# A change to a kernel

A Trainium2 kernel in raw Bass. Each change is traced through the code before it is run; then its result is given, and at the end why.

## The inputs

The reference program's inputs, by name, type and shape:

~~~text
x: float32 [8, 2048, 128]
adj: float32 [8, 2048, 2048]
L0_gnn_W: float32 [128, 128]
L0_gnn_b: float32 [128]
L1_gnn_WQ: float32 [128, 128]
L1_gnn_WK: float32 [128, 128]
L1_gnn_p: float32 [128]
L2_gnn_weight: float32 [128, 128]
L2_gnn_bias: float32 [128]
L3_gnn_W: float32 [128, 128]
L3_gnn_b: float32 [128]
~~~

## The kernel

This version passes the check below. Parts that the changes do not touch are left out, as marked.

~~~python
import concourse.bass as bass
from concourse import mybir
from contextlib import ExitStack
import numpy as np
F32 = mybir.dt.float32
F16 = mybir.dt.float16
BF16 = mybir.dt.bfloat16
I32 = mybir.dt.int32
ALU = mybir.AluOpType
ACT = mybir.ActivationFunctionType
AX = mybir.AxisListType
P = 128
BANK = 512
QUAD = 32
EPS = 1e-5
NEG_INF = -1e22
# ... lines 17 to 22 stand in the diff
    B, N, D = x.shape
    T = N // P
    CHUNKS = N // BANK
    PER = BANK // P
    STEPS = T // PER
    GROUPS = QUAD
    assert D == P and T % 2 == 0
    N_ACT = 12
    KIND = ["D"] * GROUPS
    for a in range(N_ACT):
        KIND[(a * GROUPS + GROUPS - 2) // N_ACT] = "A"
    N_OF = {k: KIND.count(k) for k in "AD"}
    RANK = [KIND[:g].count(KIND[g]) for g in range(GROUPS)]
    assert N_OF["A"] == N_ACT
    RING = 2
    assert N_OF["A"] % RING == 0 and N_OF["D"] % RING == 0
    TURN_ADJ = 2 * T
    TURN_PROJ = STEPS // 2
    TURN_ATT = 2 * T
    TURN_PER = TURN_ADJ + TURN_PROJ * 4 + TURN_ATT
    ACC_HALF = STEPS // 2
    ACC_PER = [8 * ACC_HALF + T, 8 * ACC_HALF]
    adj_turned = nc.dram_tensor("adj_turned", (B * T, P, N), F32, kind="Internal").ap()
    with ExitStack() as ctx:
        def sb(name, shape, dt=F32):
            return ctx.enter_context(nc.sbuf_tensor(name, shape, dt))
        def sem(name):
            return ctx.enter_context(nc.semaphore(name))
        big = sb("big", [P, T, N])
        ring = {"D": big[:, 0:4 * RING, :], "A": big[:, 4 * RING:8 * RING, :]}
        assert 8 * RING <= T
        xin = sb("xin", [P, T, D])
        xatt = sb("xatt", [P, T, D])
        supp = sb("supp", [P, T, D])
        q_f32 = sb("q_f32", [P, N])
        q_pair = sb("q_pair", [P, N])
# ... lines 59 to 64 stand in the diff
        x_turned = sb("x_turned", [P, 2, BANK])
        agg = sb("agg", [P, PER, D])
        pre = sb("pre", [P, PER, D])
        ident = sb("ident", [P, P])
        w_raw = sb("w_raw", [P, P])
        w_sb = {n: sb("w_" + n, [P, P]) for n in ("l0", "q", "k", "l2", "l3")}
        bias = {n: sb("bias_" + n, [P, P]) for n in ("l0", "l2", "l3")}
        p_col = sb("p_col", [P, 1])
        p_abs = sb("p_abs", [P, 1])
        p_sign = sb("p_sign", [P, 1])
        sign_window = sb("sign_window", [P, 2 * QUAD - 1])
        unit_window = sb("unit_window", [P, 2 * QUAD - 1], BF16)
        minus_half = sb("minus_half", [P, T])
# ... lines 78 to 84 stand in the diff
        deg_sum = sb("deg_sum", [P, 3, T])
        dis = sb("dis", [P, 3, T])
        stats = sb("stats", [P, PER, 6])
# ... lines 88 to 99 stand in the diff
        row_sum = sb("row_sum", [P, 1])
        row_inv = sb("row_inv", [P, 1])
        att_pre = sb("att_pre", [P, D])
        att_stats = sb("att_stats", [P, 6])
        att_mom = sb("att_mom", [P, 2])
        att_var = sb("att_var", [P, 1])
        att_rstd = sb("att_rstd", [P, 1])
        score = ctx.enter_context(nc.psum_tensor("score", [P, CHUNKS, BANK], F32))
        turn = [ctx.enter_context(nc.psum_tensor(f"turn{i}", [P, BANK], F32)) for i in range(2)]
        acc = [ctx.enter_context(nc.psum_tensor(f"acc{i}", [P, BANK], F32)) for i in range(2)]
        w0_loaded = sem("w0_loaded")
        weights_loaded = sem("weights_loaded")
        wait_carried = sem("wait_carried")
        ident_cleared = sem("ident_cleared")
        ident_ready = sem("ident_ready")
# ... lines 115 to 128 stand in the diff
        acc_free = [sem(f"acc{k}_free") for k in range(2)]
        tile_stored = sem("tile_stored")
        tiles_back = [sem(f"tiles_back{s}") for s in range(STEPS)]
        degree_step = sem("degree_step")
        degrees_ready = sem("degrees_ready")
        roots_ready = sem("roots_ready")
        residual_biased = sem("residual_biased")
        pre_ready = sem("pre_ready")
        stats_ready = sem("stats_ready")
        moments_ready = sem("moments_ready")
        variance_ready = sem("variance_ready")
# ... lines 140 to 147 stand in the diff
        rows_ready = {"D": sem("vector_rows_ready"), "A": sem("scalar_rows_ready")}
        rows_used = {"D": sem("vector_rows_used"), "A": sem("scalar_rows_used")}
        scores_read = sem("scores_read")
        mask_loaded = sem("mask_loaded")
        mask_ready = sem("mask_ready")
        bank_scored = sem("bank_scored")
        row_max_ready = sem("row_max_ready")
        neg_max_ready = sem("neg_max_ready")
        exp_ready = sem("exp_ready")
        row_inv_ready = sem("row_inv_ready")
        att_stats_ready = sem("att_stats_ready")
# ... lines 159 to 161 left out
        att_output = sem("att_output")
        block = ctx.enter_context(nc.Block())
        AHEAD = 1
        GRAPH = 3
        LI = {"layer0": 0, "layer2": 1, "layer3": 2}
        def turn_use(b, stage, i=0):
            at = {"adj": 0, "proj0": TURN_ADJ, "qk": TURN_ADJ + TURN_PROJ,
                  "att": TURN_ADJ + 2 * TURN_PROJ, "proj2": TURN_ADJ + 2 * TURN_PROJ + TURN_ATT,
                  "proj3": TURN_ADJ + 3 * TURN_PROJ + TURN_ATT}[stage]
            return b * TURN_PER + i + at
        def acc_use(b, stage, k, i=0):
            h, a = ACC_HALF, T if k == 0 else 0
            at = {"proj0": 0, "layer0": h, "qk": 2 * h, "att": 4 * h, "proj2": 4 * h + a,
                  "layer2": 5 * h + a, "proj3": 6 * h + a, "layer3": 7 * h + a}[stage]
            return b * ACC_PER[k] + i + at
        def scored(blocks):
            return blocks * N_OF[KIND[-1]] + RING
        def step_of(b, stage, s):
            return b * (GRAPH * STEPS) + (LI[stage] * STEPS + s)
        def settle(engine):
            engine.sem_inc(wait_carried, 1)
        TURN_AT = {4 + 4 * c: c for c in range(CHUNKS)}
# ... lines 184 to 189 stand in the diff
            block_of(b, 0, False)
            with engine.Fori(1, T) as t:
                block_of(b, t, True)
            tail(b)
        @block.sync
        def _(sp):
            sp.dma_start(w_raw[:], w0).then_inc(w0_loaded, 16)
            for n, v in (("q", wq), ("k", wk), ("l2", w2), ("l3", w3)):
                sp.dma_start(w_sb[n][:], v).then_inc(weights_loaded, 16)
            sp.dma_start(p_col[:], p.rearrange("(d a) -> d a", a=1)).then_inc(weights_loaded, 16)
            for n, v in (("l0", b0), ("l2", b2), ("l3", b3)):
                sp.dma_start(bias[n][:], v.rearrange("(a d) -> a d", a=1).broadcast_to([P, D])) \
# ... lines 202 to 207 stand in the diff
                with sp.Fori(0, T) as t:
                    sp.dma_start(xin[:, bass.ds(t, 1), :].rearrange("p a f -> p (a f)"), nodes[b * T + t]) \
                        .then_inc(xin_loaded, 16)
                sp.wait_ge(rows_used[KIND[-1]], scored(b * T))
                for i in range(RAW):
                    sp.dma_start(raw[i][:], rows[b * T + i]).then_inc(raw_loaded[i], 16)
            def store_tiles(b, h):
                for i in range(RAW):
                    for k in range(2):
                        sp.wait_ge(turn_free[k], turn_use(b, "adj", h * (2 * RAW) + (2 * i + 2)) + AHEAD)
                    settle(sp)
                    sp.dma_start(adj_turned[b * T + h * RAW + i], big[:, bass.ds(h * RAW + i, 1), :]) \
                        .then_inc(tile_stored, 16)
            def next_rows(b, h, i):
                sp.wait_ge(turn_full[1], turn_use(b, "adj", h * (2 * RAW) + (2 * (i - RAW) + 2)))
                settle(sp)
                sp.wait_ge(raw_abs_summed, b * T + h * RAW + (i - RAW + 1))
                sp.wait_ge(raw_summed, b * T + h * RAW + (i - RAW + 1))
                settle(sp)
                sp.dma_start(raw[i][:], rows[b * T + h * RAW + i]).then_inc(raw_loaded[i], 16)
            def store_output(b, s):
                sp.wait_ge(layer_output, step_of(b, "layer3", s) + 1)
                sp.dma_start(out[b, s * BANK:(s + 1) * BANK, :].rearrange("(t p) f -> p t f", p=P),
                             xatt[:, s * PER:(s + 1) * PER, :]).then_inc(out_stored, 16)
            def masks_and_tiles(b):
                with sp.Fori(0, T) as t:
                    sp.wait_ge(turn_full[1], turn_use(b, "att", t * 2))
                    sp.dma_start(att[:], rows[b * T + t]).then_inc(mask_loaded, 16)
                sp.wait_ge(tile_stored, b * (16 * T) + 16 * T)
                sp.wait_ge(rows_used[KIND[-1]], scored(b * T + T))
                settle(sp)
# ... lines 239 to 244 stand in the diff
                    next_rows(0, h, i)
                store_tiles(0, h - 1)
# ... lines 247 to 252 stand in the diff
                        next_rows(b + 1, h, i)
                    store_output(b, h - 1)
                    next_rows(b + 1, h, RAW - 1)
                    store_tiles(b + 1, h - 1)
                store_output(b, STEPS - 1)
                store_tiles(b + 1, T // RAW - 1)
            masks_and_tiles(B - 1)
            for s in range(STEPS):
                store_output(B - 1, s)
            sp.wait_ge(out_stored, B * STEPS * 16 + AHEAD)
        @block.gpsimd
        def _(pool):
            pool.memset(ident[:], 0.0).then_inc(ident_cleared, 1)
            pool.wait_ge(ident_cleared, 1)
# ... lines 267 to 272 stand in the diff
                    pool.wait_ge(turn_full[k], turn_use(b, proj, TURN_PROJ))
                for s in range(STEPS):
                    for j in range(PER):
                        t = s * PER + j
                        ins = pool.tensor_tensor(xs[:, t, :], xs[:, t, :], bias[name][:], ALU.add)
                    ins.then_inc(residual_biased, 1)
                for s in range(STEPS):
                    w = step_of(b, stage, s) + 1
                    pool.wait_ge(moments_ready, w)
                    settle(pool)
# ... lines 283 to 292 stand in the diff
                pool.tensor_scalar(att_var[:], att_mom[:, 1:2], EPS, None, ALU.add).then_inc(att_variance_ready, 1)
# ... lines 294 to 308 stand in the diff
            if k == 0:
                return nc.vector.tensor_copy(dst, turn[0][:])
            return nc.scalar.activation(dst, turn[1][:], ACT.Copy)
        def turn_tiles(eng, k, b, h, i):
            for j, c in enumerate((k, k + 2)):
                eng.wait_ge(turn_full[k], turn_use(b, "adj", h * (2 * RAW) + (2 * i + j + 1)))
                copy_turn(k, big[:, bass.ds(h * RAW + i, 1), c * BANK:(c + 1) * BANK].rearrange("p a n -> p (a n)")) \
                    .then_inc(turn_free[k], 1)
        def scale_support(k, b, li, s):
            for j in range(PER):
                t = s * PER + j
                dst, src, by = supp[:, t, :], acc[k][:, j * P:(j + 1) * P], dis[:, li, t:t + 1]
                if k == 0:
                    ins = nc.vector.tensor_scalar(dst, src, by, None, ALU.mult)
                else:
                    ins = nc.scalar.activation(dst, src, ACT.Copy, scale=by)
            ins.then_inc(acc_free[k], 1)
        def project(eng, k, b, proj, li, free_waits):
            for j in range(STEPS // 2):
                eng.wait_ge(turn_full[k], turn_use(b, proj, j + 1))
                copy_turn(k, x_turned[:, k, :]).then_inc(turn_free[k], 1)
                if j == 0:
                    free_waits()
                eng.wait_ge(acc_full[k], acc_use(b, proj, k, j + 1))
                scale_support(k, b, li, 2 * j + k)
        @block.scalar
        def _(act):
            act.wait_ge(weights_loaded, 16 * 8)
# ... lines 337 to 344 stand in the diff
            def exponentials(n):
                act.wait_ge(neg_max_ready, n)
                nc.scalar.activation(att[:], att[:], ACT.Exp, bias=neg_max[:], accum_out=row_sum[:]).then_inc(exp_ready, 1)
            def copy_weights(b, t, c):
                k = c % 2
                act.wait_ge(turn_full[k], turn_use(b, "att", t * 2 + (c // 2 + 1)))
                nc.scalar.activation(att_turned[:, k, :], turn[k][:], ACT.Copy).then_inc(turn_free[k], 1)
            def att_block(b, t, before):
                n = b * T + t
                for g in range(GROUPS):
                    if before and g == EXP_AT:
# ... lines 356 to 358 left out
                    if KIND[g] == "A":
                        act.wait_ge(rows_used["A"], n * N_OF["A"] + (RANK[g] + 1))
                        for u in range(P // QUAD):
                            ins = nc.scalar.activation(ring["A"][:, RANK[g] % RING * 4 + u, :], q_f32[:], ACT.Relu,
                                                       bias=k_f32[:, bass.ds(t * P + (QUAD * u + g), 1)])
                        ins.then_inc(rows_ready["A"], 1)
            def att_tail(b):
                exponentials(b * T + T)
                for c in (1, 3):
                    copy_weights(b, T - 1, c)
            def turn_block(b, h, i):
                act.wait_ge(raw_loaded[i], b * (16 * T // RAW) + h * 16 + 16)
# ... lines 371 to 376 stand in the diff
                for g in range(STEPS):
                    if g < 2:
                        act.wait_ge(turn_full[1], turn_use(b, "qk", g + 1))
# ... lines 380 to 393 stand in the diff
                project(act, 1, b, "proj3", 2, lambda: act.wait_ge(layer_output, step_of(b, "layer3", 0)))
                if more:
                    for t in range(T):
                        turn_block(b + 1, t // RAW, t % RAW)
                act.wait_ge(acc_full[1], acc_use(b, "layer3", 1, ACC_HALF))
            with act.Fori(0, T // RAW) as h:
                for i in range(RAW):
                    turn_block(0, h, i)
            with act.Fori(0, B - 1) as b:
                batch(b, True)
            batch(B - 1, False)
        @block.vector
# ... lines 406 to 415 stand in the diff
                    dve.wait_ge(acc_free[1], acc_use(b, stage, 1) + AHEAD)
                k = s % 2
                w = step_of(b, stage, s) + 1
                left = acc_use(b, stage, k, s // 2 + 1)
                dve.wait_ge(acc_full[k], left)
                src = acc[k][:].rearrange("p (j f) -> p j f", j=PER)
                if stage != "layer3":
                    nc.vector.tensor_tensor(agg[:], src, supp[:, s * PER:(s + 1) * PER, :], ALU.add) \
                        .then_inc(acc_free[k], 1)
                    dve.wait_ge(acc_free[k], left + AHEAD)
                    src = agg
                dve.wait_ge(residual_biased, w)
                for j in range(PER):
                    t = s * PER + j
                    ins = nc.vector.scalar_tensor_tensor(out=pre[:, j, :], in0=src[:, j, :],
                                                         scalar=dis[:, li, t:t + 1], in1=xs[:, t, :],
                                                         op0=ALU.mult, op1=ALU.add)
                if stage == "layer3":
                    ins.then_inc(acc_free[k], 1)
                    dve.wait_ge(acc_free[k], left + AHEAD)
                else:
                    ins.then_inc(pre_ready, 1)
                    dve.wait_ge(pre_ready, b * (2 * STEPS) + (li * STEPS + s + 1))
                for j in range(PER):
                    ins = nc.vector.bn_stats(stats[:, j, :], pre[:, j, :])
                ins.then_inc(stats_ready, 1)
                dve.wait_ge(stats_ready, w)
                settle(dve)
                for j in range(PER):
                    ins = nc.vector.bn_aggr(moments[:, j, :], stats[:, j, :])
                ins.then_inc(moments_ready, 1)
                dve.wait_ge(rstd_ready, w)
                for j in range(PER):
                    ins = nc.vector.tensor_scalar(xs[:, s * PER + j, :], pre[:, j, :], moments[:, j, 0:1],
                                                  rstd[:, j:j + 1], ALU.subtract, ALU.mult)
                ins.then_inc(layer_output, 1)
                dve.wait_ge(layer_output, w)
# ... lines 453 to 458 stand in the diff
                    if c < CHUNKS - 1:
                        dve.wait_ge(bank_scored, n * (CHUNKS - 1) + (c + 2 - CHUNKS))
                    else:
                        dve.wait_ge(rows_used[KIND[-1]], scored(n))
                    settle(dve)
                    part = att[:, c * BANK:(c + 1) * BANK]
                    nc.vector.tensor_tensor_reduce(out=part, in0=score[:, c, :], in1=part,
                                                   scale=1.0, scalar=-3.0e38, op0=ALU.add, op1=ALU.max,
                                                   accum_out=bank_max[:, c:c + 1]).then_inc(scores_read, 1)
                dve.wait_ge(scores_read, n * CHUNKS + CHUNKS)
                nc.vector.tensor_reduce(row_max[:], bank_max[:], AX.X, ALU.max).then_inc(row_max_ready, 1)
                dve.wait_ge(row_max_ready, n)
                nc.vector.tensor_scalar(neg_max[:], row_max[:], -1.0, None, ALU.mult).then_inc(neg_max_ready, 1)
            def copy_weights(b, t, c):
                dve.wait_ge(turn_full[0], turn_use(b, "att", t * 2 + (c // 2 + 1)))
                copy_turn(0, att_turned[:, 0, :]).then_inc(turn_free[0], 1)
            def norm_inputs(b, t):
                n = b * T + t + 1
                dve.wait_ge(exp_ready, n)
                nc.vector.reciprocal(row_inv[:], row_sum[:]).then_inc(row_inv_ready, 1)
                dve.wait_ge(row_inv_ready, n)
                dve.wait_ge(att_output, b * T + t + AHEAD)
                dve.wait_ge(acc_full[0], acc_use(b, "att", 0, t + 1))
                nc.vector.scalar_tensor_tensor(out=att_pre[:], in0=acc[0][:, 0:D], scalar=row_inv[:],
                                               in1=xin[:, bass.ds(t, 1), :].rearrange("p a f -> p (a f)"),
                                               op0=ALU.mult, op1=ALU.add).then_inc(acc_free[0], 1)
                dve.wait_ge(acc_free[0], acc_use(b, "att", 0, t + 1) + AHEAD)
                nc.vector.bn_stats(att_stats[:], att_pre[:]).then_inc(att_stats_ready, 1)
                dve.wait_ge(att_stats_ready, n)
                settle(dve)
                nc.vector.bn_aggr(att_mom[:], att_stats[:]).then_inc(att_moments_ready, 1)
            def att_out(b, t):
                dve.wait_ge(att_rstd_ready, b * T + t + 1)
                nc.vector.tensor_scalar(xatt[:, bass.ds(t, 1), :].rearrange("p a f -> p (a f)"), att_pre[:],
                                        att_mom[:, 0:1], att_rstd[:], ALU.subtract, ALU.mult).then_inc(att_output, 1)
            def att_block(b, t, before):
                n = b * T + t
                for g in range(GROUPS):
                    if before and g == NORM_AT:
# ... lines 498 to 503 stand in the diff
                            if before and (g, u) == MASKED_AT:
                                masked_scores(n)
                            ins = nc.vector.tensor_scalar(ring["D"][:, RANK[g] % RING * 4 + u, :], q_pair[:],
                                                          k_pair[:, bass.ds(t * P + (QUAD * u + g), 1)], None, ALU.max)
                        ins.then_inc(rows_ready["D"], 1)
            def att_tail(b):
                masked_scores(b * T + T)
                for c in (0, 2):
                    copy_weights(b, T - 1, c)
                norm_inputs(b, T - 1)
                att_out(b, T - 1)
# ... lines 515 to 530 stand in the diff
                dve.wait_ge(degree_step, b * 3 + 1)
                nc.vector.scalar_tensor_tensor(out=diag_fix[:, 0, :], in0=diag[:], scalar=-1.0, in1=diag[:],
                                               op0=ALU.mult, op1=ALU.max)
                nc.vector.scalar_tensor_tensor(out=diag_fix[:, 1, :], in0=diag_one[:], scalar=-1.0, in1=diag_one[:],
                                               op0=ALU.mult, op1=ALU.max).then_inc(degree_step, 1)
                dve.wait_ge(degree_step, b * 3 + 2)
                nc.vector.tensor_tensor(diag_more[:], diag_fix[:, 1, :], diag_fix[:, 0, :], ALU.subtract) \
                    .then_inc(degree_step, 1)
# ... lines 539 to 544 stand in the diff
                graph_layer(b, "layer0", xin)
                for g in range(STEPS):
                    if g < 2:
# ... lines 548 to 587 stand in the diff
                project(dve, 0, b, "proj2", 1, lambda: None)
                graph_layer(b, "layer2", xatt)
                project(dve, 0, b, "proj3", 2, lambda: None)
                for s in range(STEPS):
                    if more:
                        for t in turned_beside(s):
                            turn_block(b + 1, t // RAW, t % RAW)
                        if s == STEPS - 1:
                            turn_block(b + 1, T // RAW - 1, RAW - 1)
                            degrees(b + 1)
                    layer_step(b, "layer3", xatt, s)
            with dve.Fori(0, T // RAW) as h:
                for i in range(RAW):
                    turn_block(0, h, i)
            degrees(0)
            with dve.Fori(0, B - 1) as b:
                batch(b, True)
            batch(B - 1, False)
        @block.tensor
        def _(pe):
            for k in range(2):
                pe.sem_inc(turn_free[k], AHEAD)
                pe.sem_inc(acc_free[k], AHEAD)
# ... lines 611 to 624 stand in the diff
                    ins = nc.tensor.transpose(turn[k][:, j * P:(j + 1) * P], src(j), ident[:])
                ins.then_inc(turn_full[k], 1)
            def project(b, stage, xs, arrived, multiply):
                def turn_step(g):
                    arrived(g)
                    turn_four(b, stage, g % 2, g // 2, lambda j: xs[:, g * PER + j, :])
                turn_step(0)
                for g in range(STEPS):
                    if g + 1 < STEPS:
                        turn_step(g + 1)
                    pe.wait_ge(turn_free[g % 2], turn_use(b, stage, g // 2 + 1) + AHEAD)
                    multiply(g)
            def support(b, stage, name):
                def multiply(g):
                    k = g % 2
                    pe.wait_ge(acc_free[k], acc_use(b, stage, k, g // 2) + AHEAD)
                    for j in range(PER):
                        ins = nc.tensor.matmul(acc[k][:, j * P:(j + 1) * P], x_turned[:, k, j * P:(j + 1) * P],
                                               w_sb[name][:], start=True, stop=True)
                    ins.then_inc(acc_full[k], 1)
                return multiply
            def turn_chunk(b, h, i, c):
                if c == 0:
                    pe.wait_ge(raw_loaded[i], b * (16 * T // RAW) + h * 16 + 16)
                turn_four(b, "adj", c % 2, h * (2 * RAW) + (2 * i + c // 2),
                          lambda j: raw[i][:, (c * PER + j) * P:(c * PER + j + 1) * P])
            def graph_layer(b, stage, arrived, beside=None):
                for k in range(2):
                    pe.wait_ge(acc_free[k], acc_use(b, stage, k) + AHEAD)
                for s in range(STEPS):
                    k = s % 2
                    pe.wait_ge(acc_free[k], acc_use(b, stage, k, s // 2) + AHEAD)
                    arrived(s)
                    for j in range(PER):
                        t = s * PER + j
                        for m in range(T):
                            ins = nc.tensor.matmul(acc[k][:, j * P:(j + 1) * P], big[:, t, m * P:(m + 1) * P],
                                                   supp[:, m, :], start=(m == 0), stop=(m == T - 1))
                            if j == PER - 1 and m == T - 1:
                                ins.then_inc(acc_full[k], 1)
                            if beside is not None:
                                beside(s, j * T + m)
            def turn_beside(b, s, n):
# ... lines 668 to 672 left out
                if t in turned_beside(s):
                    turn_chunk(b, t // RAW, t % RAW, c)
            def queries_keys(b):
                def multiply(g):
                    for k, name in enumerate(("q", "k")):
                        pe.wait_ge(acc_free[k], acc_use(b, "qk", k, g) + AHEAD)
                        nc.tensor.matmul(acc[k][:], w_sb[name][:], x_turned[:, g % 2, :], start=True, stop=True) \
                            .then_inc(acc_full[k], 1)
                return multiply
            def turn_weights(b, t, c):
                turn_four(b, "att", c % 2, t * 2 + c // 2, lambda j: att[:, (c * PER + j) * P:(c * PER + j + 1) * P])
            def weigh(b, t, c):
                k = c % 2
                pe.wait_ge(turn_free[k], turn_use(b, "att", t * 2 + (c // 2 + 1)) + AHEAD)
                if c == 0:
                    pe.wait_ge(acc_free[0], acc_use(b, "att", 0, t) + AHEAD)
                for j in range(PER):
                    ins = nc.tensor.matmul(acc[0][:, 0:D], att_turned[:, k, j * P:(j + 1) * P], xin[:, c * PER + j, :],
                                           start=(c == 0 and j == 0), stop=(c == CHUNKS - 1 and j == PER - 1))
                if c == CHUNKS - 1:
                    ins.then_inc(acc_full[0], 1)
            def att_block(b, t, before):
                n = b * T + t
                for g in range(GROUPS):
# ... lines 697 to 704 left out
                    window = unit_window if kind == "D" else sign_window
                    for c in range(CHUNKS):
                        if g == 0:
                            pe.wait_ge(scores_read, n * CHUNKS + (c + 1))
                        for part in range(2 if kind == "D" else 1):
                            for u in range(P // QUAD):
                                row = ring[kind][:, RANK[g] % RING * 4 + u, :]
                                row = halves(row)[:, c * BANK:(c + 1) * BANK, part] if kind == "D" else \
                                    row[:, c * BANK:(c + 1) * BANK]
                                ins = nc.tensor.matmul(score[QUAD * u:QUAD * (u + 1), c, :],
                                                       window[:, QUAD - 1 - g:2 * QUAD - 1 - g], row,
                                                       start=(g == 0 and part == 0), stop=(g == GROUPS - 1 and (kind == "A" or part == 1)),
                                                       tile_position=(0, QUAD * u))
                        if g == GROUPS - 1 and c < CHUNKS - 1:
                            ins.then_inc(bank_scored, 1)
                    ins.then_inc(rows_used[kind], 1)
# ... lines 721 to 727 left out
            def batch(b, more):
# ... lines 729 to 731 left out
                project(b, "qk", xin, lambda g: pe.wait_ge(layer_output, step_of(b, "layer0", g) + 1), queries_keys(b))
                attention(pe, b, att_block, att_tail)
                project(b, "proj2", xatt, lambda g: pe.wait_ge(att_output, b * T + (g + 1) * PER + AHEAD),
# ... lines 735 to 738 left out
                if more:
                    graph_layer(b, "layer3", lambda t: None, lambda s, n: turn_beside(b + 1, s, n))
                    for c in range(CHUNKS):
                        turn_chunk(b + 1, T // RAW - 1, RAW - 1, c)
                else:
                    graph_layer(b, "layer3", lambda t: None)
            with pe.Fori(0, T // RAW) as h:
                for i in range(RAW):
                    for c in range(CHUNKS):
                        turn_chunk(0, h, i, c)
            with pe.Fori(0, B - 1) as b:
                batch(b, True)
            batch(B - 1, False)
_INS = ["x", "adj", "L0_gnn_W", "L0_gnn_b", "L1_gnn_WQ", "L1_gnn_WK", "L1_gnn_p", "L2_gnn_weight", "L2_gnn_bias",
        "L3_gnn_W", "L3_gnn_b"]
_OUTS = [((8, 2048, 128), "float32")]
def kernel(**inputs):
# ... lines 756 to 765 left out
    for i, (shape, dtype) in enumerate(_OUTS):
# ... lines 767 to 772 left out
~~~

## The check

Each version is built for the chip and then run in the instruction-level simulator with its race detector on. The run must end, and the outputs must be finite and agree with the reference within bounds. A version can fail by a data race, a semaphore race, a deadlock, NaN or inf, wrong values, a read of memory that it has not written, or a refusal by the build. The simulator fills memory that was never written with NaN and refuses most reads of bytes that still belong to an earlier tile.

## Change 1, to the kernel above

~~~diff
--- before.py
+++ after.py
@@ -17,6 +17,7 @@
 FLOAT_EXPONENT = 0x7F800000
 HIGH_11_BITS = -(1 << 13)
 UP = 8192.0
+NORM_BOUND = 1.01 * P
 def halves(words):
     return words[:, :].bitcast(F16).rearrange("p (n e) -> p n e", e=2)
 def build(nc, x, adj, w0, b0, wq, wk, p, w2, b2, w3, b3, out):
@@ -59,6 +60,7 @@
         k_f32 = sb("k_f32", [P, N])
         k_pair = supp[:, :, :].rearrange("p t d -> p (t d)")
         att = sb("att", [P, N])
+        q_high, k_high = big[:, 1, :], big[:, 3, :]
         raw = [q_f32, q_pair, k_f32, att]
         RAW = len(raw)
         att_turned = sb("att_turned", [P, 2, BANK])
@@ -78,7 +80,6 @@
         deg = sb("deg", [P, T])
         deg_abs = sb("deg_abs", [P, T])
         diag = sb("diag", [P, T])
-        diag_prod = sb("diag_prod", [P, P])
         diag_one = sb("diag_one", [P, T])
         diag_fix = sb("diag_fix", [P, 2, T])
         diag_more = sb("diag_more", [P, T])
@@ -88,12 +89,15 @@
         moments = sb("moments", [P, PER, 2])
         var_eps = sb("var_eps", [P, PER])
         rstd = sb("rstd", [P, PER])
-        peak = sb("peak", [P, 2])
-        peak1 = sb("peak1", [P, 1])
-        peak2 = sb("peak2", [P, 1])
+        plus_half = sb("plus_half", [P, 1])
+        ones = sb("ones", [P, 2])
+        norm2 = sb("norm2", [P, 2])
+        bound2 = sb("bound2", [P, 1])
+        bound = sb("bound", [P, 1])
+        bound_p = sb("bound_p", [P, 1])
         unit = sb("unit", [P, 1])
         unit_inv = sb("unit_inv", [P, 1])
-        scale_up = sb("scale_up", [P, 2])
+        scale_up = sb("scale_up", [P, 1])
         bank_max = sb("bank_max", [P, CHUNKS])
         row_max = sb("row_max", [P, 1])
         neg_max = sb("neg_max", [P, 1])
@@ -115,14 +119,18 @@
         windows_cleared = sem("windows_cleared")
         minus_half_ready = sem("minus_half_ready")
         p_split = sem("p_split")
-        sign_window_ready = sem("sign_window_ready")
+        unit_step = sem("unit_step")
+        squares_ready = sem("squares_ready")
+        norms_ready = sem("norms_ready")
+        bound_ready = sem("bound_ready")
+        scale_ready = sem("scale_ready")
         w0_turned = sem("w0_turned")
         w0_ready = sem("w0_ready")
         xin_loaded = sem("xin_loaded")
         raw_loaded = [sem(f"raw{i}_loaded") for i in range(RAW)]
         raw_abs_summed = sem("raw_abs_summed")
         raw_summed = sem("raw_summed")
-        diag_summed = sem("diag_summed")
+        diag_loaded = sem("diag_loaded")
         turn_full = [sem(f"turn{k}_full") for k in range(2)]
         turn_free = [sem(f"turn{k}_free") for k in range(2)]
         acc_full = [sem(f"acc{k}_full") for k in range(2)]
@@ -140,8 +148,6 @@
         rstd_ready = sem("rstd_ready")
         layer_output = sem("layer_output")
         out_stored = sem("out_stored")
-        peak_step = sem("peak_step")
-        scaled_up = sem("scaled_up")
         high_ready = sem("high_ready")
         low_written = sem("low_written")
         high_written = sem("high_written")
@@ -184,6 +190,7 @@
         COPY_AT = {8 + 4 * c: c for c in range(CHUNKS)}
         MULTIPLY_AT = {10 + 4 * c: c for c in range(CHUNKS)}
         MASKED_AT, EXP_AT, NORM_AT, OUTPUT_AT = (1, 2), 5, 26, 30
+        MASK_AT = 24
         def turned_beside(s):
             return range(max(0, s * PER - 1), s * PER + PER - 1)
         def attention(engine, b, block_of, tail):
@@ -202,6 +209,11 @@
                     .then_inc(weights_loaded, 16)
             rows = adj.rearrange("b (t p) m -> (b t) p m", p=P)
             nodes = x.rearrange("b (t p) f -> (b t) p f", p=P)
+            diagonals = adj.rearrange("b n m -> b (n m)")[:, 0:N * N:N + 1].rearrange("b (t p) -> b p t", p=P)
+            def load_diagonal(b):
+                sp.wait_ge(degrees_ready, b + AHEAD)
+                settle(sp)
+                sp.dma_start(diag[:], diagonals[b], allow_slow_non_contiguous=True).then_inc(diag_loaded, 16)
             def first_loads(b):
                 sp.wait_ge(att_output, b * T + AHEAD)
                 settle(sp)
@@ -239,6 +251,7 @@
                 for s in range(STEPS):
                     with sp.Fori(s * PER, (s + 1) * PER) as t:
                         sp.dma_start(big[:, bass.ds(t, 1), :], adj_turned[b * T + t]).then_inc(tiles_back[s], 16)
+            load_diagonal(0)
             first_loads(0)
             with sp.Fori(1, T // RAW) as h:
                 for i in range(RAW):
@@ -247,6 +260,7 @@
             store_tiles(0, T // RAW - 1)
             with sp.Fori(0, B - 1) as b:
                 masks_and_tiles(b)
+                load_diagonal(b + 1)
                 first_loads(b + 1)
                 for h in range(1, T // RAW):
                     for i in range(RAW - 1):
@@ -267,6 +281,8 @@
             pool.affine_select(out=ident[:], in_=ident[:], compare_op=ALU.not_equal, fill=1.0, base=0,
                                pattern=[[-1, P]], channel_multiplier=1).then_inc(ident_ready, 1)
             pool.wait_ge(minus_half_ready, 1)
+            pool.wait_ge(bound_ready, 2)
+            pool.tensor_tensor(bound[:], bound2[:], plus_half[:], ALU.pow).then_inc(bound_ready, 1)
             pool.wait_ge(weights_loaded, 16 * 8)
             def graph_layer(b, stage, proj, xs, name):
                 for k in range(2):
@@ -283,10 +299,6 @@
                     pool.tensor_scalar(var_eps[:], moments[:, :, 1], EPS, None, ALU.add).then_inc(variance_ready, 1)
                     pool.wait_ge(variance_ready, w)
                     pool.tensor_tensor(rstd[:], var_eps[:], minus_half[:, 0:PER], ALU.pow).then_inc(rstd_ready, 1)
-            def mask(n):
-                pool.wait_ge(mask_loaded, n * 16 + 16)
-                settle(pool)
-                pool.tensor_scalar(att[:], att[:], 0.0, NEG_INF, ALU.is_le, ALU.mult).then_inc(mask_ready, 1)
             def att_root(n):
                 pool.wait_ge(att_moments_ready, n)
                 settle(pool)
@@ -294,15 +306,12 @@
                 pool.wait_ge(att_variance_ready, n)
                 pool.tensor_tensor(att_rstd[:], att_var[:], minus_half[:, 0:1], ALU.pow).then_inc(att_rstd_ready, 1)
             with pool.Fori(0, B) as b:
-                pool.wait_ge(degrees_ready, b + 1)
+                pool.wait_ge(degrees_ready, b + 1 + AHEAD)
                 for i in range(GRAPH):
                     pool.tensor_tensor(dis[:, i, :], deg_sum[:, i, :], minus_half[:], ALU.pow).then_inc(roots_ready, 1)
                 graph_layer(b, "layer0", "proj0", xin, "l0")
-                mask(b * T)
-                with pool.Fori(1, T) as t:
-                    mask(b * T + t)
+                with pool.Fori(1, T + 1) as t:
                     att_root(b * T + t)
-                att_root(b * T + T)
                 graph_layer(b, "layer2", "proj2", xatt, "l2")
                 graph_layer(b, "layer3", "proj3", xatt, "l3")
         def copy_turn(k, dst):
@@ -337,8 +346,6 @@
             act.wait_ge(windows_cleared, 2)
             nc.scalar.activation(p_abs[:], p_col[:], ACT.Abs).then_inc(p_split, 1)
             nc.scalar.activation(p_sign[:], p_col[:], ACT.Sign).then_inc(p_split, 1)
-            act.wait_ge(p_split, 2)
-            nc.scalar.activation(sign_window[:, QUAD - 1:QUAD], p_sign[:], ACT.Copy).then_inc(sign_window_ready, 1)
             act.wait_ge(w0_turned, 1)
             nc.scalar.activation(w_sb["l0"][:], score[:, 0, 0:P], ACT.Copy).then_inc(w0_ready, 1)
             act.wait_ge(w0_ready, 1)
@@ -371,6 +378,12 @@
                 nc.scalar.activation(score[:].rearrange("p c n -> p (c n)"), raw[i][:], ACT.Abs,
                                      accum_out=deg_abs[:, bass.ds(h * RAW + i, 1)]).then_inc(raw_abs_summed, 1)
                 turn_tiles(act, 1, b, h, i)
+            def high_halves(b, g):
+                cols = slice(g * BANK, (g + 1) * BANK)
+                act.wait_ge(high_ready, b * STEPS + (g + 1))
+                nc.scalar.activation(halves(q_pair)[:, cols, 1], q_high[:, cols], ACT.Copy)
+                nc.scalar.activation(halves(k_pair)[:, cols, 1], k_high[:, cols], ACT.Copy, scale=-1.0) \
+                    .then_inc(high_written, 1)
             def batch(b, more):
                 act.wait_ge(roots_ready, b * GRAPH + 1)
                 project(act, 1, b, "proj0", 0, lambda: None)
@@ -380,14 +393,13 @@
                         copy_turn(1, x_turned[:, 1, :]).then_inc(turn_free[1], 1)
                     act.wait_ge(acc_full[1], acc_use(b, "qk", 1, g + 1))
                     nc.scalar.activation(k_f32[:, g * BANK:(g + 1) * BANK], acc[1][:], ACT.Copy,
-                                         scale=p_abs[:]).then_inc(acc_free[1], 1)
-                act.wait_ge(high_ready, b + 1)
-                for i, dst in enumerate((q_pair, k_pair)):
-                    ins = nc.scalar.activation(halves(dst)[:, :, 1], big[:, 2 * i + 1, :], ACT.Copy)
-                ins.then_inc(high_written, 1)
+                                         scale=scale_up[:]).then_inc(acc_free[1], 1)
+                    if g > 0:
+                        high_halves(b, g - 1)
+                high_halves(b, STEPS - 1)
                 act.wait_ge(tile_stored, b * (16 * T) + 16 * T)
                 act.wait_ge(acc_free[1], acc_use(b, "qk", 1, STEPS) + AHEAD)
-                act.wait_ge(low_written, b + 1)
+                act.wait_ge(low_written, b * STEPS + STEPS)
                 attention(act, b, att_block, att_tail)
                 act.wait_ge(roots_ready, b * GRAPH + GRAPH)
                 project(act, 1, b, "proj2", 1, lambda: act.wait_ge(rows_used[KIND[-1]], scored(b * T + T)))
@@ -406,10 +418,36 @@
         def _(dve):
             nc.vector.memset(sign_window[:], 0.0).then_inc(windows_cleared, 1)
             nc.vector.memset(unit_window[:], 0.0).then_inc(windows_cleared, 1)
+            nc.vector.memset(plus_half[:], 0.5)
+            nc.vector.memset(ones[:], 1.0)
             nc.vector.memset(minus_half[:], -0.5).then_inc(minus_half_ready, 1)
             dve.wait_ge(windows_cleared, 2)
             dve.wait_ge(p_split, 2)
             dve.wait_ge(ident_ready, 1)
+            dve.wait_ge(weights_loaded, 16 * 8)
+            dve.wait_ge(minus_half_ready, 1)
+            for i, name in enumerate(("q", "k")):
+                nc.vector.tensor_tensor(pre[:, i, :], w_sb[name][:], w_sb[name][:], ALU.mult) \
+                    .then_inc(squares_ready, 1)
+            dve.wait_ge(norms_ready, 1)
+            for i in range(2):
+                ins = nc.vector.tensor_scalar(norm2[:, i:i + 1], acc[i][:, 0:1], NORM_BOUND, None, ALU.mult)
+            ins.then_inc(bound_ready, 1)
+            dve.wait_ge(bound_ready, 1)
+            nc.vector.tensor_tensor(bound2[:], norm2[:, 0:1], norm2[:, 1:2], ALU.max).then_inc(bound_ready, 1)
+            dve.wait_ge(bound_ready, 3)
+            nc.vector.tensor_scalar(bound_p[:], bound[:], p_abs[:], 1e-30, ALU.mult, ALU.max).then_inc(unit_step, 1)
+            dve.wait_ge(unit_step, 1)
+            nc.vector.tensor_scalar(unit[:].bitcast(I32), bound_p[:].bitcast(I32), FLOAT_EXPONENT, None,
+                                    ALU.bitwise_and).then_inc(unit_step, 1)
+            dve.wait_ge(unit_step, 2)
+            for window in (unit_window, sign_window):
+                nc.vector.tensor_scalar(window[:, QUAD - 1:QUAD], unit[:], p_sign[:], 1.0 / UP, ALU.mult, ALU.mult)
+            nc.vector.reciprocal(unit_inv[:], unit[:]).then_inc(unit_step, 1)
+            dve.wait_ge(unit_step, 3)
+            nc.vector.tensor_scalar(scale_up[:], unit_inv[:], p_abs[:], UP, ALU.mult, ALU.mult) \
+                .then_inc(scale_ready, 1)
+            dve.wait_ge(scale_ready, 1)
             def layer_step(b, stage, xs, s):
                 li = LI[stage]
                 if s == 0:
@@ -453,6 +491,10 @@
             def graph_layer(b, stage, xs):
                 for s in range(STEPS):
                     layer_step(b, stage, xs, s)
+            def mask(n):
+                dve.wait_ge(mask_loaded, n * 16 + 16)
+                settle(dve)
+                nc.vector.tensor_scalar(att[:], att[:], 0.0, NEG_INF, ALU.is_le, ALU.mult).then_inc(mask_ready, 1)
             def masked_scores(n):
                 dve.wait_ge(mask_ready, n)
                 for c in range(CHUNKS):
@@ -498,6 +540,8 @@
                         norm_inputs(b, t - 1)
                     if before and g == OUTPUT_AT:
                         att_out(b, t - 1)
+                    if g == MASK_AT:
+                        mask(n)
                     if KIND[g] == "D":
                         dve.wait_ge(rows_used["D"], n * N_OF["D"] + (RANK[g] + 1))
                         for u in range(P // QUAD):
@@ -515,16 +559,13 @@
             def turn_block(b, h, i):
                 t = h * RAW + i
                 dve.wait_ge(raw_loaded[i], b * (16 * T // RAW) + h * 16 + 16)
-                nc.vector.tensor_reduce(deg[:, bass.ds(t, 1)], raw[i][:], AX.X, ALU.add)
-                nc.vector.tensor_tensor(diag_prod[:], raw[i][:, bass.ds(t * P, P)], ident[:], ALU.mult) \
-                    .then_inc(raw_summed, 1)
+                nc.vector.tensor_reduce(deg[:, bass.ds(t, 1)], raw[i][:], AX.X, ALU.add).then_inc(raw_summed, 1)
                 turn_tiles(dve, 0, b, h, i)
-                dve.wait_ge(raw_summed, b * T + h * RAW + (i + 1))
-                nc.vector.tensor_reduce(diag[:, bass.ds(t, 1)], diag_prod[:], AX.X, ALU.add).then_inc(diag_summed, 1)
-                dve.wait_ge(diag_summed, b * T + h * RAW + (i + 1))
             def degrees(b):
-                dve.wait_ge(diag_summed, b * T + T)
+                dve.wait_ge(raw_summed, b * T + T)
+                dve.wait_ge(diag_loaded, b * 16 + 16)
                 dve.wait_ge(raw_abs_summed, b * T + T)
+                settle(dve)
                 nc.vector.tensor_scalar(deg_sum[:, 0, :], deg[:], 1.0, None, ALU.add)
                 nc.vector.tensor_scalar(deg_sum[:, 2, :], deg[:], 1e-8, None, ALU.add)
                 nc.vector.tensor_scalar(diag_one[:], diag[:], 1.0, None, ALU.add).then_inc(degree_step, 1)
@@ -539,6 +580,17 @@
                 dve.wait_ge(degree_step, b * 3 + 3)
                 nc.vector.tensor_tensor(deg_sum[:, 1, :], deg_abs[:], diag_more[:], ALU.add) \
                     .then_inc(degrees_ready, 1)
+            def split(b, g):
+                cols = slice(g * BANK, (g + 1) * BANK)
+                for k, src, high in ((0, q_f32, q_high), (1, k_f32, k_high)):
+                    dve.wait_ge(acc_free[k], acc_use(b, "qk", k, g + 1) + AHEAD)
+                    ins = nc.vector.tensor_scalar(high[:, cols].bitcast(I32), src[:, cols].bitcast(I32),
+                                                  HIGH_11_BITS, None, ALU.bitwise_and)
+                ins.then_inc(high_ready, 1)
+                dve.wait_ge(high_ready, b * STEPS + (g + 1))
+                nc.vector.tensor_tensor(halves(q_pair)[:, cols, 0], q_f32[:, cols], q_high[:, cols], ALU.subtract)
+                nc.vector.tensor_tensor(halves(k_pair)[:, cols, 0], k_high[:, cols], k_f32[:, cols], ALU.subtract) \
+                    .then_inc(low_written, 1)
             def batch(b, more):
                 dve.wait_ge(roots_ready, b * GRAPH + 1)
                 project(dve, 0, b, "proj0", 0, lambda: None)
@@ -548,40 +600,15 @@
                         dve.wait_ge(turn_full[0], turn_use(b, "qk", g + 1))
                         copy_turn(0, x_turned[:, 0, :]).then_inc(turn_free[0], 1)
                     dve.wait_ge(acc_full[0], acc_use(b, "qk", 0, g + 1))
-                    nc.vector.tensor_scalar(q_f32[:, g * BANK:(g + 1) * BANK], acc[0][:], p_abs[:], None, ALU.mult) \
+                    nc.vector.tensor_scalar(q_f32[:, g * BANK:(g + 1) * BANK], acc[0][:], scale_up[:], None, ALU.mult) \
                         .then_inc(acc_free[0], 1)
-                for k in range(2):
-                    dve.wait_ge(acc_free[k], acc_use(b, "qk", k, STEPS) + AHEAD)
-                nc.vector.tensor_reduce(peak[:, 0:1], q_f32[:], AX.X, ALU.max, apply_absolute_value=True)
-                nc.vector.tensor_reduce(peak[:, 1:2], k_f32[:], AX.X, ALU.max, apply_absolute_value=True) \
-                    .then_inc(peak_step, 1)
-                dve.wait_ge(peak_step, b * 5 + 1)
-                nc.vector.scalar_tensor_tensor(out=peak1[:], in0=peak[:, 0:1], scalar=1e-30, in1=peak[:, 1:2],
-                                               op0=ALU.max, op1=ALU.max).then_inc(peak_step, 1)
-                dve.wait_ge(peak_step, b * 5 + 2)
-                nc.vector.tensor_scalar(unit[:].bitcast(I32), peak1[:].bitcast(I32), FLOAT_EXPONENT, None,
-                                        ALU.bitwise_and).then_inc(peak_step, 1)
-                dve.wait_ge(peak_step, b * 5 + 3)
-                nc.vector.tensor_scalar(unit_window[:, QUAD - 1:QUAD], unit[:], p_sign[:], 1.0 / UP, ALU.mult, ALU.mult)
-                nc.vector.reciprocal(unit_inv[:], unit[:]).then_inc(peak_step, 1)
-                dve.wait_ge(peak_step, b * 5 + 4)
-                nc.vector.tensor_scalar(scale_up[:, 0:1], unit_inv[:], UP, None, ALU.mult)
-                nc.vector.tensor_scalar(scale_up[:, 1:2], unit_inv[:], -UP, None, ALU.mult).then_inc(peak_step, 1)
-                dve.wait_ge(peak_step, b * 5 + 5)
-                dve.wait_ge(tile_stored, b * (16 * T) + 16 * T)
-                nc.vector.tensor_scalar(big[:, 0, :], q_f32[:], scale_up[:, 0:1], None, ALU.mult)
-                nc.vector.tensor_scalar(big[:, 2, :], k_f32[:], scale_up[:, 1:2], None, ALU.mult).then_inc(scaled_up, 1)
-                dve.wait_ge(scaled_up, b + 1)
-                for i in range(2):
-                    ins = nc.vector.tensor_scalar(big[:, 2 * i + 1, :].bitcast(I32), big[:, 2 * i, :].bitcast(I32),
-                                                  HIGH_11_BITS, None, ALU.bitwise_and)
-                ins.then_inc(high_ready, 1)
-                dve.wait_ge(high_ready, b + 1)
-                for i, dst in enumerate((q_pair, k_pair)):
-                    ins = nc.vector.tensor_tensor(halves(dst)[:, :, 0], big[:, 2 * i, :], big[:, 2 * i + 1, :], ALU.subtract)
-                ins.then_inc(low_written, 1)
-                dve.wait_ge(low_written, b + 1)
-                dve.wait_ge(high_written, b + 1)
+                    if g == 0:
+                        dve.wait_ge(tile_stored, b * (16 * T) + 16 * T)
+                    else:
+                        split(b, g - 1)
+                split(b, STEPS - 1)
+                dve.wait_ge(low_written, b * STEPS + STEPS)
+                dve.wait_ge(high_written, b * STEPS + STEPS)
                 dve.wait_ge(out_stored, b * (16 * STEPS) + AHEAD)
                 attention(dve, b, att_block, att_tail)
                 dve.wait_ge(roots_ready, b * GRAPH + GRAPH)
@@ -611,14 +638,19 @@
             for kind in "AD":
                 pe.sem_inc(rows_used[kind], RING)
             pe.sem_inc(scores_read, CHUNKS)
-            for ahead in (att_output, out_stored):
+            for ahead in (att_output, out_stored, degrees_ready):
                 pe.sem_inc(ahead, AHEAD)
             pe.wait_ge(ident_ready, 1)
             pe.wait_ge(w0_loaded, 16)
             nc.tensor.transpose(score[:, 0, 0:P], w_raw[:], ident[:]).then_inc(w0_turned, 1)
             pe.wait_ge(w0_ready, 1)
             pe.wait_ge(weights_loaded, 16 * 8)
-            pe.wait_ge(sign_window_ready, 1)
+            pe.wait_ge(squares_ready, 2)
+            pe.wait_ge(minus_half_ready, 1)
+            for i in range(2):
+                ins = nc.tensor.matmul(acc[i][:, 0:2], pre[:, i, :], ones[:], start=True, stop=True)
+            ins.then_inc(norms_ready, 1)
+            pe.wait_ge(scale_ready, 1)
             def turn_four(b, stage, k, i, src):
                 pe.wait_ge(turn_free[k], turn_use(b, stage, i) + AHEAD)
                 for j in range(PER):
~~~

### Trace

1. Hunks in order.
- `NORM_BOUND = 1.01 * P` is new.
- `q_high, k_high` name `big[:, 1, :]` and `big[:, 3, :]`.
- `diag_prod` and the `peak*` tensors go. `plus_half`, `ones`, `norm2`, `bound2`, `bound` and `bound_p` come, and `scale_up` becomes [P,1].
- Semaphores: `unit_step`, `squares_ready`, `norms_ready`, `bound_ready`, `scale_ready` and `diag_loaded` replace `sign_window_ready`, `diag_summed`, `peak_step` and `scaled_up`.
- `MASK_AT = 24`; `mask` moves from Pool to Vector.
- SP gains `load_diagonal`.
- Pool computes `bound`, and its `degrees_ready` wait grows by `AHEAD`.
- Scalar loses the `sign_window` write and gains `high_halves` per bank.
- Vector gains the start-up chain and `split(b, g)`; `turn_block` and `degrees` change.
- PE pre-increments `degrees_ready` and adds two matmuls into `acc0`/`acc1`.

2. Start-up order. Does anything wait in a circle? Pool raises `ident_ready` first, then waits `minus_half_ready` 1 (a Vector memset) and `bound_ready` 2. Vector waits `p_split` 2, which Scalar gives after `windows_cleared` 2. It then waits `weights_loaded` 128: q, k, l2, l3, p_col and three biases are 8 DMAs of 16. It writes two squares, so `squares_ready` is 2. PE passes `w0_ready`, multiplies and raises `norms_ready`. Vector writes `norm2` (`bound_ready` 1) and `bound2` (2), Pool's pow makes 3, and Vector waits 3. Each wait value has one possible set of increments. Then `unit_step` runs 1, 2, 3 and `scale_ready` 1, which PE awaits. The chain ends.

3. First reads of new names. `ones` and `plus_half` are memset without an increment before the `minus_half` memset, whose increment PE and Pool await. The Trainium skill's PSUM page states that the Vector queue is strict FIFO, so both are covered. `norm2`'s first column shares its increment with the second. `pre` is squared, read by PE, and next written only after Vector has passed `norms_ready`.

4. Operands. `acc[i][:, 0:2]` takes lhsT [128,128] and rhs [128,2], both fp32, inside one bank with start=True. Vector reads the two banks in separate instructions. PE reuses the accumulators only after `pe.wait_ge(scale_ready, 1)`, which follows those reads. Pool touches only SBUF tensors. The bf16 window output is in SBUF. Net space shrinks by the 512 bytes of `diag_prod` against a few narrow tensors.

5. Is the norm the right one? The matmul gives sum over k of W[k,m]^2 at partition m, matching query output m = sum over k of W[k,m]x[k]. `xin` after layer0 is mean-subtracted and scaled by rstd, so its squared norm is at most 128. Hence |q|^2 <= norm2/1.01, and the max covers q and k. With `unit` the power of two at or below `bound_p`, `scale_up*q` stays below 2*8192 = 16384, under the fp16 limit. Typical values sit about 11 times lower, near 1000, and high plus low halves still keep some 22 bits.

6. Does every consumer carry the new scale? `q_f32` and `k_f32` are now q|p|UP/unit. Both windows hold unit*sign/UP, and both row kinds come back to the old product. For the pair path, q low is `q_f32 - q_high`; k high is `scale=-1.0` of `k_high`; k low is `k_high - k_f32` = -(k - k_high). Signs agree with the old negated `k`. With p = 0, `bound_p` is 1e-30, `unit_inv` is finite and `scale_up` is 0, so no inf arises.

7. Is `scale_up` ready for Scalar? Its first use follows `acc_full[1]` from PE, which waited `scale_ready`. The windows precede `scale_up` on the Vector FIFO, so PE sees them as well.

8. `split`, b = 0. At g=0 Vector evacuates and waits `tile_stored` 256. At g=1 it evacuates bank 1, then split(0) waits `acc_free[1]` for Scalar's first evacuation, masks into `big` slots 1 and 3, and sets `high_ready` to 1. Scalar at g=1 evacuates and waits `high_ready` 1. At g=2 the same holds with 2, and split(3) after the loop gives 4. Could Scalar block PE? PE's multiply(g) needs evacuation g-1 only, and both engines have done that before waiting for split(g-2). No cycle.

9. Does writing `big` early hit layer0? Layer0's PE reads of `big` and `supp` ended before the `acc_full` values that Vector awaited in `layer_step`. SP's stores from `big` ended by `tile_stored` 256, before split(0). Scalar's writes to `k_pair`, which aliases `supp`, follow `high_ready`, hence the same order. `tile_stored` for b+1 depends on SP stores issued after `store_output(b, ...)`, not on the next qk phase, so moving this wait earlier adds no cycle.

10. Ring reuse: Vector rows overwrite `big` slots 0 to 7, including both high tiles. Scalar's last read raises `high_written` to 4b+4, and Vector waits `b * STEPS + STEPS`. Scalar waits `low_written` 4b+4 before reading `q_f32`. `high_halves` and the low subtraction write different fp16 halves.

11. Mask on Vector: can block t deadlock at g=24? SP loads mask t after `turn_full[1]` reaches 2t attention uses, meaning chunk 3 of row t-1 was transposed, planned at `TURN_AT` g=16. Vector at g=24 has already needed `rows_used` for groups within its ring of 2, near g=20, so PE is past 16. The PE lines holding that call are left out, but the table is printed. For t=0, 2t=0 needs only the qk turns, already finished. Last block t=15: mask(n) makes `mask_ready` b*16+16, and `att_tail` waits exactly this.

12. Does dropping Pool's mask unorder `att`? Scalar's exp of t-1 precedes PE's transposes, those precede the DMA, and `mask_loaded` precedes the Vector write. `masked_scores` waits `mask_ready`. Pool's `Fori(1, T + 1)` still serves roots 1 to 16.

13. Diagonal. The slice 0:4194304:2049 has 2048 entries, the last at 2047*2049 = 4194303, in bounds. Splitting (t p) gives a [128,16] source matching `diag`. It makes 2048 four-byte descriptors, 128 per engine over 16 engines, far below the 65,535 in the Trainium skill's DMA page. Batch 0 waits `degrees_ready` 1, which only PE can give, as degrees(0) needs `diag_loaded` 16. Batch 1 waits 2, after degrees(0) finished all reads of `diag`. Pool waits b+2, so it needs both increments.

14. `degrees` now waits `raw_summed` b*16+16, incremented by the `deg` reduce itself, so the same-engine read of `deg` is covered. `next_rows` uses the same counts, one increment per tile. Inside layer3, degrees(b+1) needs load_diagonal(b+1), issued right after masks_and_tiles(b) and dependent only on degrees(b). No circle.

15. Weighing: no fault was found on printed lines. The riskiest new access is the write of `q_high`/`k_high` into `big` and its reuse by the ring; `tile_stored` before split(0) and `high_written` at b*STEPS+STEPS close it. Remaining doubt lies in how the builder takes the strided diagonal DMA and in the left-out lines. The forecast is a pass.

Verdict before the run: it passes the check (chance of passing: 85 in 100).

### Result

The version passed the check. It also gave the right result on a Trainium2 chip.

## Why change 1 passed

A near version failed with a data race:

~~~text
PsumBankConflict: PSUM bank conflict (core 0): Activation WRITE(score) and the earlier PE WRITE(score) both use PSUM bank 0, partitions 0-31, and nothing orders them: the earlier instruction is PE instruction #2 and engine Activation is only synchronized with PE instructions through #1.
Prior Instruction I-5610 :  PE Matmult wait:S[minus_half_ready]>=1 out=[dt.float32@score_set:[[2048, 128], [1, 2]]] in=[dt.float32@ones_set:[[2, 128], [1, 2]], dt.float32@pre_set:[[512, 128], [1, 128]]] start_tensor_calc=True stop_tensor_calc=True tile_size=(128, 128) tile_position=(0, 0) 
[cut]
~~~

From that version to this one:

~~~diff
--- before.py
+++ after.py
@@ -432,5 +432,5 @@
             dve.wait_ge(norms_ready, 1)
             for i in range(2):
-                ins = nc.vector.tensor_scalar(norm2[:, i:i + 1], score[:, i, 0:1], NORM_BOUND, None, ALU.mult)
+                ins = nc.vector.tensor_scalar(norm2[:, i:i + 1], acc[i][:, 0:1], NORM_BOUND, None, ALU.mult)
             ins.then_inc(bound_ready, 1)
             dve.wait_ge(bound_ready, 1)
@@ -649,5 +649,5 @@
             pe.wait_ge(minus_half_ready, 1)
             for i in range(2):
-                ins = nc.tensor.matmul(score[:, i, 0:2], pre[:, i, :], ones[:], start=True, stop=True)
+                ins = nc.tensor.matmul(acc[i][:, 0:2], pre[:, i, :], ones[:], start=True, stop=True)
             ins.then_inc(norms_ready, 1)
             pe.wait_ge(scale_ready, 1)
~~~

The start-up norms could most easily have broken on the choice of PSUM bank. PE writes them, in `nc.tensor.matmul(acc[i][:, 0:2], pre[:, i, :], ones[:], start=True, stop=True)`, while other engines already run.

After `act.wait_ge(w0_ready, 1)` nothing printed makes Scalar wait for the norms before its first `ACT.Abs` write of `score`. Once `raw_loaded` arrives, `turn_block` writes all of `score` with `ACT.Abs`. The near version put the norms in `score[:, i, 0:2]`. Its message names that pair: the PE Matmult waiting on `minus_half_ready`, and an Activation write of `score` in bank 0, partitions 0-31, with Activation synchronized with PE only through #1, likely the `w0` transpose. The PSUM page gives the rule: two engines on one bank and quadrant need an order between them, whichever columns they touch.

With `acc`, Scalar's first access to `acc[1]` comes after `act.wait_ge` on `acc_full[1]` in `project`. PE raises that only after `pe.wait_ge(scale_ready, 1)`. Vector's norm reads come after `dve.wait_ge(norms_ready, 1)` and before its increment of `scale_ready`. So PE's write, Vector's reads and the later uses are ordered. The kernel before the change had no norm matmul; its `score` transpose was followed by Scalar's own copy and `w0_ready`.

The trace in hindsight. The forecast was right. Step 4 decided it with `pe.wait_ge(scale_ready, 1)`, and step 7 adds Scalar's side, first use after `acc_full[1]`. Neither asked what `score` would have done, and step 15 ranked `q_high`/`k_high` as the riskier access.

Recounted: `weights_loaded` 128, `tile_stored` 256, last diagonal index 4194303, D groups 20, turns at 4, 8, 12 and 16, and PE past group 19 when Vector reaches `MASK_AT`.

Step 11 said that its PE call is left out. Step 12 rests, without saying so, on left-out placements of the exponential and the transposes. Steps 3 and 7 take completion order from a page that says strict FIFO. The result settles step 15's doubt about building the strided DMA, and the chip run gave the right result.

To carry over. When start-up work borrows a PSUM bank, list every engine that later touches that bank and find the wait that orders each one after the borrowed write and its reads; disjoint columns do not help.
